# Finer hand-over between TensorE and ScalarE in the feed-forward phase, and an earlier query/key projection in the attention steps

A Trainium2 kernel in raw Bass, reviewed for correctness before it was run.

## The reference

~~~python
import numpy as np
import jax
import jax.numpy as jnp
def _softmax(x, axis=-1):
    return jax.nn.softmax(x, axis=axis)
def _gelu(x):
    return jax.nn.gelu(x, approximate=True)
def _silu(x):
    return jax.nn.silu(x)
def _sigmoid(x):
    return jax.nn.sigmoid(x)
def _layernorm(x, axis=-1, eps=1e-05):
    m = jnp.mean(x, axis=axis, keepdims=True)
    v = jnp.var(x, axis=axis, keepdims=True)
    return (x - m) / jnp.sqrt(v + eps)
def _scatter_add(tgt, idx, src, axis=0):
    return tgt.at[idx].add(src)
def _segment_sum(src, seg, n):
    return jax.ops.segment_sum(src, seg, n)
kernel_name = 'mk_decoder_preln_d1_seqx_r8_ffeecb'
def setup_inputs(seed: int=0):
    np.random.seed(seed)
    _w = jnp.asarray
    def _rec_inputs():
        import jax
        import jax.numpy as jnp
        _rk = jax.random.key(seed)
        x = -0.0002928 + 1 * jax.random.normal(jax.random.fold_in(_rk, 1), (8, 256, 128), jnp.float32)
        _lenS = 256 - jax.random.randint(jax.random.fold_in(_rk, 7), (8,), 0, max(1, 256 // 4) + 1, jnp.int32)
        _lenS2 = 256 - jax.random.randint(jax.random.fold_in(_rk, 8), (8,), 0, max(1, 256 // 4) + 1, jnp.int32)
        _ctx_1024P = jax.random.normal(jax.random.fold_in(_rk, 11), (8, 16, 128), jnp.float32)
        _ctx_1024c = jax.random.dirichlet(jax.random.fold_in(_rk, 511), 0.3 * jnp.ones((16,), jnp.float32), (8, 256))
        _ctx_1024t = jnp.einsum('bsk,bkd->bsd', _ctx_1024c, _ctx_1024P)
        _ctx_1024t = _ctx_1024t * jax.lax.rsqrt(jnp.mean(jnp.square(_ctx_1024t)) + 1e-12) * 0.953939
        ctx_1024 = -1.39393e-06 + 0.999914 * (_ctx_1024t + 0.3 * jax.random.normal(jax.random.fold_in(_rk, 611), (8, 256, 128), jnp.float32))
        _validS = jnp.arange(256)[None, :] < _lenS[:, None]
        _validS2 = jnp.arange(256)[None, :] < _lenS2[:, None]
        _causal = jnp.tril(jnp.ones((256, 256), dtype=bool))
        mask_BxS2_bf1 = jnp.ones((8, 256), dtype=bool)
        return (x, ctx_1024, mask_BxS2_bf1)
    x, ctx_1024, mask_BxS2_bf1 = _rec_inputs()
    def _L0_attn_setup():
        import jax, jax.numpy as jnp
        import numpy as np
        B, S, D = (1, 512, 128)
        H, W = (16, 64)
        HD = D // H
        key = jax.random.key(seed)
        k1, k2, k3 = jax.random.split(key, 3)
        x = jax.random.normal(k1, (B, S, D), dtype=jnp.float32)
        w_qkv = jax.random.normal(k2, (D, 3 * D), dtype=jnp.float32) * 0.02
        w_out = jax.random.normal(k3, (D, D), dtype=jnp.float32) * 0.02
        return {'x': x, 'w_qkv': w_qkv, 'w_out': w_out}
    _L0_attn_all = _L0_attn_setup()
    _L0_attn_in = {k: v for k, v in _L0_attn_all.items() if k in ('w_qkv', 'w_out')}
    del _L0_attn_all
    def _L0_xattn_setup():
        import jax, jax.numpy as jnp
        import numpy as np
        N_HEADS = 16
        D_MODEL = 128
        HEAD_DIM = D_MODEL // N_HEADS
        MASK_FILL = -100000000.0
        def _split_heads(x):
            B, S, _ = x.shape
            return x.reshape(B, S, N_HEADS, HEAD_DIM).transpose(0, 2, 1, 3)
        key = jax.random.key(seed)
        ks = jax.random.split(key, 12)
        B, L, P = (2, 256, 256)
        s = 1.0 / np.sqrt(D_MODEL).astype(np.float32)
        inp = {'q': jax.random.normal(ks[0], (B, L, D_MODEL), dtype=jnp.float32), 'k': jax.random.normal(ks[1], (B, P, D_MODEL), dtype=jnp.float32), 'v': jax.random.normal(ks[2], (B, P, D_MODEL), dtype=jnp.float32), 'attention_mask': jnp.ones((B, P), dtype=bool), 'Wq': jax.random.normal(ks[3], (D_MODEL, D_MODEL), dtype=jnp.float32) * s, 'bq': jnp.zeros((D_MODEL,), dtype=jnp.float32), 'Wk': jax.random.normal(ks[4], (D_MODEL, D_MODEL), dtype=jnp.float32) * s, 'bk': jnp.zeros((D_MODEL,), dtype=jnp.float32), 'Wv': jax.random.normal(ks[5], (D_MODEL, D_MODEL), dtype=jnp.float32) * s, 'bv': jnp.zeros((D_MODEL,), dtype=jnp.float32), 'Wo': jax.random.normal(ks[6], (D_MODEL, D_MODEL), dtype=jnp.float32) * s, 'bo': jnp.zeros((D_MODEL,), dtype=jnp.float32)}
        return inp
    _L0_xattn_all = _L0_xattn_setup()
    _L0_xattn_in = {k: v for k, v in _L0_xattn_all.items() if k in ('Wq', 'bq', 'Wk', 'bk', 'Wv', 'bv', 'Wo', 'bo')}
    del _L0_xattn_all
    def _L0_ffn_setup():
        import jax, jax.numpy as jnp
        import numpy as np
        B, S, D_MODEL, D_HIDDEN = (4, 256, 128, 512)
        def act_quant(x):
            scale = 127.0 / jnp.clip(jnp.max(jnp.abs(x), axis=-1, keepdims=True), 1e-05)
            return jnp.clip(jnp.round(x * scale), -128, 127) / scale
        def weight_quant(w):
            scale = 1.0 / jnp.clip(jnp.mean(jnp.abs(w)), 1e-05)
            return jnp.clip(jnp.round(w * scale), -1, 1) / scale
        def bit_linear(x, w):
            xq = x + jax.lax.stop_gradient(act_quant(x) - x)
            wq = w + jax.lax.stop_gradient(weight_quant(w) - w)
            return jnp.einsum('bsd,hd->bsh', xq, wq)
        def depthwise_conv1d(x_bcl, w, b):
            y = jax.lax.conv_general_dilated(x_bcl, w, window_strides=(1,), padding=[(1, 1)], dimension_numbers=('NCH', 'OIH', 'NCH'), feature_group_count=x_bcl.shape[1])
            return y + b[None, :, None]
        key = jax.random.key(seed)
        ks = jax.random.split(key, 5)
        lim1 = 1.0 / np.sqrt(D_MODEL)
        lim2 = 1.0 / np.sqrt(D_HIDDEN)
        limc = 1.0 / np.sqrt(3.0)
        return {'x': jax.random.normal(ks[0], (B, S, D_MODEL), dtype=jnp.float32), 'w1': jax.random.uniform(ks[1], (D_HIDDEN, D_MODEL), jnp.float32, -lim1, lim1), 'conv_w': jax.random.uniform(ks[2], (D_HIDDEN, 1, 3), jnp.float32, -limc, limc), 'conv_b': jax.random.uniform(ks[3], (D_HIDDEN,), jnp.float32, -limc, limc), 'w2': jax.random.uniform(ks[4], (D_MODEL, D_HIDDEN), jnp.float32, -lim2, lim2)}
    _L0_ffn_all = _L0_ffn_setup()
    _L0_ffn_in = {k: v for k, v in _L0_ffn_all.items() if k in ('w1', 'conv_w', 'conv_b', 'w2')}
    del _L0_ffn_all
    return {'x': x, 'ctx_1024': ctx_1024, 'mask_BxS2_bf1': mask_BxS2_bf1, 'L0_attn_w_qkv': _L0_attn_in['w_qkv'], 'L0_attn_w_out': _L0_attn_in['w_out'], 'L0_xattn_Wq': _L0_xattn_in['Wq'], 'L0_xattn_bq': _L0_xattn_in['bq'], 'L0_xattn_Wk': _L0_xattn_in['Wk'], 'L0_xattn_bk': _L0_xattn_in['bk'], 'L0_xattn_Wv': _L0_xattn_in['Wv'], 'L0_xattn_bv': _L0_xattn_in['bv'], 'L0_xattn_Wo': _L0_xattn_in['Wo'], 'L0_xattn_bo': _L0_xattn_in['bo'], 'L0_ffn_w1': _L0_ffn_in['w1'], 'L0_ffn_conv_w': _L0_ffn_in['conv_w'], 'L0_ffn_conv_b': _L0_ffn_in['conv_b'], 'L0_ffn_w2': _L0_ffn_in['w2']}
def reference(x, ctx_1024, mask_BxS2_bf1, L0_attn_w_qkv, L0_attn_w_out, L0_xattn_Wq, L0_xattn_bq, L0_xattn_Wk, L0_xattn_bk, L0_xattn_Wv, L0_xattn_bv, L0_xattn_Wo, L0_xattn_bo, L0_ffn_w1, L0_ffn_conv_w, L0_ffn_conv_b, L0_ffn_w2):
    import jax
    import jax.numpy as jnp
    def _L0_attn_ref(x, w_qkv, w_out):
        import jax, jax.numpy as jnp
        import numpy as np
        B, S, D = (1, 512, 128)
        H, W = (16, 64)
        HD = D // H
        b, s, d = x.shape
        qkv = x @ w_qkv
        q, k, v = jnp.split(qkv, 3, axis=-1)
        to_heads = lambda t: t.reshape(b, s, H, HD).transpose(0, 2, 1, 3)
        q, k, v = map(to_heads, (q, k, v))
        C = s // W
        qc = q.reshape(b, H, C, W, HD)
        kc = k.reshape(b, H, C, W, HD)
        vc = v.reshape(b, H, C, W, HD)
        zero = jnp.zeros_like(kc[:, :, :1])
        k_prev = jnp.concatenate([zero, kc[:, :, :-1]], axis=2)
        v_prev = jnp.concatenate([jnp.zeros_like(vc[:, :, :1]), vc[:, :, :-1]], axis=2)
        kcat = jnp.concatenate([k_prev, kc], axis=3)
        vcat = jnp.concatenate([v_prev, vc], axis=3)
        scores = jnp.einsum('bhcqd,bhckd->bhcqk', qc, kcat) / HD ** 0.5
        wq = jnp.arange(W)
        jk = jnp.arange(2 * W)
        ci = jnp.arange(C)
        causal = wq[:, None] + W >= jk[None, :]
        valid = ci[:, None, None] * W + jk[None, None, :] - W >= 0
        mask = causal[None] & valid
        scores = jnp.where(mask[None, None], scores, -jnp.inf)
        attn = jax.nn.softmax(scores, axis=-1)
        out = jnp.einsum('bhcqk,bhckd->bhcqd', attn, vcat)
        out = out.reshape(b, H, s, HD).transpose(0, 2, 1, 3).reshape(b, s, d)
        return out @ w_out
    def _L0_xattn_ref(q, k, v, attention_mask, Wq, bq, Wk, bk, Wv, bv, Wo, bo):
        import jax, jax.numpy as jnp
        import numpy as np
        N_HEADS = 16
        D_MODEL = 128
        HEAD_DIM = D_MODEL // N_HEADS
        MASK_FILL = -100000000.0
        def _split_heads(x):
            B, S, _ = x.shape
            return x.reshape(B, S, N_HEADS, HEAD_DIM).transpose(0, 2, 1, 3)
        qm = _split_heads(q @ Wq.T + bq)
        km = _split_heads(k @ Wk.T + bk)
        vm = _split_heads(v @ Wv.T + bv)
        scores = jnp.einsum('bnlh,bnph->bnlp', qm, km) / np.sqrt(HEAD_DIM).astype(np.float32)
        mask = attention_mask[:, None, None, :]
        scores = jnp.where(mask, scores, MASK_FILL)
        attn = jax.nn.softmax(scores, axis=-1)
        out = jnp.einsum('bnlp,bnph->bnlh', attn, vm)
        B, _, L, _ = out.shape
        out = out.transpose(0, 2, 1, 3).reshape(B, L, D_MODEL)
        return out @ Wo.T + bo
    def _L0_ffn_ref(x, w1, conv_w, conv_b, w2):
        import jax, jax.numpy as jnp
        import numpy as np
        B, S, D_MODEL, D_HIDDEN = (4, 256, 128, 512)
        def act_quant(x):
            scale = 127.0 / jnp.clip(jnp.max(jnp.abs(x), axis=-1, keepdims=True), 1e-05)
            return jnp.clip(jnp.round(x * scale), -128, 127) / scale
        def weight_quant(w):
            scale = 1.0 / jnp.clip(jnp.mean(jnp.abs(w)), 1e-05)
            return jnp.clip(jnp.round(w * scale), -1, 1) / scale
        def bit_linear(x, w):
            xq = x + jax.lax.stop_gradient(act_quant(x) - x)
            wq = w + jax.lax.stop_gradient(weight_quant(w) - w)
            return jnp.einsum('bsd,hd->bsh', xq, wq)
        def depthwise_conv1d(x_bcl, w, b):
            y = jax.lax.conv_general_dilated(x_bcl, w, window_strides=(1,), padding=[(1, 1)], dimension_numbers=('NCH', 'OIH', 'NCH'), feature_group_count=x_bcl.shape[1])
            return y + b[None, :, None]
        h = bit_linear(x, w1)
        h = depthwise_conv1d(h.transpose(0, 2, 1), conv_w, conv_b)
        h = h.transpose(0, 2, 1)
        h = jax.nn.silu(h)
        return bit_linear(h, w2)
    x = x + _L0_attn_ref(_layernorm(x, axis=-1), L0_attn_w_qkv, L0_attn_w_out)
    x = x + _L0_xattn_ref(_layernorm(x, axis=-1), ctx_1024, ctx_1024, mask_BxS2_bf1, L0_xattn_Wq, L0_xattn_bq, L0_xattn_Wk, L0_xattn_bk, L0_xattn_Wv, L0_xattn_bv, L0_xattn_Wo, L0_xattn_bo)
    x = x + _L0_ffn_ref(_layernorm(x, axis=-1), L0_ffn_w1, L0_ffn_conv_w, L0_ffn_conv_b, L0_ffn_w2)
    return x
_drawn_inputs = setup_inputs
def setup_inputs(seed=0):
    import zlib
    import numpy as np
    out = dict(_drawn_inputs(seed))
    spreads = {'L0_xattn_bq': (0.0, 0.399),
     'L0_xattn_bk': (0.0, 0.8),
     'L0_xattn_bv': (0.0, 0.1),
     'L0_xattn_bo': (0.0, 0.1)}
    factors = {'L0_attn_w_qkv': 7.703, 'L0_attn_w_out': 7.564}
    for name, (base, spread) in spreads.items():
        noise = np.random.default_rng([zlib.crc32(name.encode()), seed]).standard_normal(out[name].shape)
        drawn = base * np.exp(spread * noise) if base else spread * noise
        out[name] = jnp.asarray(drawn.astype(out[name].dtype))
    for name, factor in factors.items():
        out[name] = (out[name] * factor).astype(out[name].dtype)
    return out
~~~

## The kernel before

This version passed the check below.

Parts that the change does not touch are left out, as marked.

~~~python
from contextlib import ExitStack
import concourse.bass as bass
from concourse import mybir
F32 = mybir.dt.float32
BF16 = mybir.dt.bfloat16
U32 = mybir.dt.uint32
ACT = mybir.ActivationFunctionType
ALU = mybir.AluOpType
AX = mybir.AxisListType
P = 128
B, S, D = 8, 256, 128
TPB = S // P
H, HD = 16, 8
W = 64
CH = S // W
FH = 512
NB = FH // P
PAIRS = H // 2
SLOT = 64
MROW = 48
SETS = H // 4
VW = 32
SCALE = float(HD) ** -0.5
MASKED = -1.0e30
EPS = 1e-5
ROUND = 1.5 * 2.0 ** 23
QMAX = 127.0
TINY = 1e-5
RING = (6, 7)
Q_HIGH, Q_MID, Q_LOW = (0, 2, 3), (1, 4, 2), 3
K_HIGH, K_MID, K_LOW = (1, 1, 3), (0, 5, 2), 4
def decoder_kernel(nc, x, ctx_in, w_qkv, w_out, wq, bq, wk, bk, wv, bv, wo, bo, w1, conv_w, conv_b, w2, mask_in, out):
    with ExitStack() as ctx:
        def sb(name, shape, dt=F32):
            return ctx.enter_context(nc.sbuf_tensor(name, shape, dt))
        def sem(name):
            return ctx.enter_context(nc.semaphore(name))
        X = sb("X", [P, (B + 1) * TPB, D])
        CTX = sb("CTX", [P, (B + 1) * TPB, D])
        ps = ctx.enter_context(nc.psum_tensor("ps", [P, 8, 512], F32))
# ... lines 41 to 70 left out
        QT = sb("QT", [P, 2, PAIRS, 2, S], BF16)
        KT = sb("KT", [P, 2, PAIRS, W + S], BF16)
        V = sb("V", [P, 2, CH, H, VW])
# ... lines 74 to 91 left out
        rest = sb("rest", [P, 2, TPB * H, HD])
        def bank(n, dt=F32):
            return ps[:, n, :] if dt is F32 else ps[:, n, :].bitcast(dt)
        def tile_at(buf, b, t):
# ... lines 96 to 101 left out
        with nc.Block() as block:
# ... lines 103 to 116 left out
            def _(act):
# ... lines 118 to 120 left out
                with nc.allow_non_contiguous_dma(reason="512 biases, once"):
                    act.dma_start(cb_sb[:], conv_b.rearrange("(n p) -> p n", p=P)).then_inc(f_in, 16)
                act.wait_ge(s_wps, 1)
                nc.scalar.copy(wT[:].rearrange("p n d -> p (n d)"), bank(0)).then_inc(s_wT, 1)
            @block.gpsimd
            def _(g):
# ... lines 127 to 204 left out
            def _(pe):
# ... lines 206 to 210 left out
                pe.wait_ge(s_dc, 10)
                nc.tensor.matmul(bank(1)[:, 0:2], ones[:], wsum[:], start=True, stop=True).then_inc(s_sum, 1)
                pe.wait_ge(s_f, 1)
                nc.tensor.transpose(bank(1)[:, P:P + B * TPB], mask_f[:], identf[0:B * TPB, 0:B * TPB]).then_inc(s_wps, 1)
                pe.wait_ge(s_f, 1)
                for i in range(2):
# ... lines 217 to 225 left out
        def attention(cross):
            NS = 8 if cross else CH
            NM = 16 if cross else 8
# ... lines 229 to 247 left out
            def pe_program(pe):
# ... lines 249 to 301 left out
                def max_scores(b, p, i):
# ... lines 303 to 307 left out
                    if not (isinstance(b, int) and b == 0 and i < 2):
                        pe.wait_ge(m_max, NM * b + i - 1)
                    if cross:
                        t, j, pr0 = i % 2, i // 2 % 2, 2 * (i // 4)
# ... lines 312 to 315 left out
                    else:
                        t, j, pr0 = i // 4, i // 2 % 2, 4 * (i % 2)
                        nc.tensor.matmul(mb, identb[:], mask_q[:, t:t + 1, :].to_broadcast([P, 4, P]),
                                         start=True, stop=False, skip_group_check=True)
                        for u in range(4):
                            pr = pr0 + u
                            for cc in range(2):
                                k0 = W * (2 * t + cc)
                                last = nc.tensor.matmul(
                                    mb[W * cc:W * cc + W, u * P:(u + 1) * P],
                                    QT[:, p, pr, j, k0:k0 + W],
                                    KT[:, p, pr, k0:k0 + P],
                                    start=False, stop=(u == 3), skip_group_check=True)
                    last.then_inc(m_ps, 1)
                def max_turn(b, p, free):
                    pe.wait_ge(m_max, NM * b + NM)
                    for s_, v_ in free:
                        pe.wait_ge(s_, v_)
                    for t in range(TPB):
                        last = nc.tensor.transpose(ring(13, BF16)[0:H, t * P:(t + 1) * P], negm[:, t, :], identb[:])
                    last.then_inc(mT_ps, 1)
                def scores(b, p, g):
                    if g == 0:
                        pe.wait_ge(m_row, 32 * b + 32)
                    if not (isinstance(b, int) and b == 0 and g < 2):
                        pe.wait_ge(s_exp, NS * b + g - 1)
                    for i in range(2):
                        o = bank(2 * (g % 2) + i)
                        if cross:
                            last = nc.tensor.matmul(o, KT[:, p, g, W + i * P:W + (i + 1) * P], QT[:, p, g, :, :],
                                                    start=True, stop=True)
                        else:
                            nc.tensor.matmul(o, identb[:], mask_k[:, min(g, 1):min(g, 1) + 1, :].to_broadcast([P, 8, W]),
                                             start=True, stop=False, skip_group_check=True)
                            for u in range(4):
                                pr = 4 * i + u
                                last = nc.tensor.matmul(o[:, u * 2 * W:(u + 1) * 2 * W],
                                                        KT[:, p, pr, W * g:W * g + P],
                                                        QT[:, p, pr, :, W * g:W * g + W],
                                                        start=False, stop=(u == 3), skip_group_check=True)
                    last.then_inc(s_ps, 1)
                def pv(b, p, i, free):
# ... lines 358 to 400 left out
                def project(b, free):
# ... lines 402 to 404 left out
                    if cross:
                        nc.tensor.matmul(ring(8)[:, 0:TPB * D], onesb[:], bias3[:, 3:4, :].to_broadcast([P, TPB, D]),
                                         start=True, stop=False, skip_group_check=True)
                    for t in range(TPB):
                        last = nc.tensor.matmul(ring(8)[:, t * D:(t + 1) * D], oT[:, t * P:(t + 1) * P],
# ... lines 410 to 412 left out
                def step(b, p, fin, nxt):
                    q = 1 - p
                    if nxt:
                        stack_turn(b + 1, q, 0, [(o_done, 2 * b)] if fin else [(rest_done, b + 2)])
                        stack_turn(b + 1, q, 1, [(mT_sb, b + 1)])
                        stack_turn(b + 1, q, 2, [(qT_even, 2 * b + 3), (qT_odd, 2 * b + 3)])
                        stack_turn(b + 1, q, 3, [(kT_sb, 2 * b + 3)])
                    scores(b, p, 0)
                    if nxt:
                        v_project(b + 1, q, [(qT_even, 2 * b + 4), (qT_odd, 2 * b + 4)])
                    scores(b, p, 1)
                    if fin:
                        o_turn(b - 1, 0, [(kT_sb, 2 * b + 4)] if nxt else [(mT_sb, b + 1)])
                        o_turn(b - 1, 1, [(v_sb, b + 2)] if nxt else [])
                    m = 0
                    def maxes(count):
                        nonlocal m
                        if nxt:
                            for _ in range(count):
                                max_scores(b + 1, q, m)
                                m += 1
                    per = NM // 8
                    maxes(per)
                    if cross:
                        scores(b, p, 2)
                    maxes(per)
                    if fin:
                        oT_turn(b - 1, [(o_norm, 2 * b - 1)])
                    maxes(per)
                    if cross:
                        scores(b, p, 3)
                    if fin:
                        project(b - 1, [(o_norm, 2 * b)])
                    if nxt:
                        x_turn(b + 2, p, [(oT_sb, b)] if fin else [(kT_sb, 2 * b + 4)])
                    maxes(per)
                    scores(b, p, 4 if cross else 2)
                    if nxt:
                        qk_project(b + 2, p, [(y_done, b)] if fin else [(v_sb, b + 2)])
                    free = [(xT_sb, b + 3)] if nxt else [(oT_sb, b)]
                    pv(b, p, 0, free)
                    maxes(per)
                    if cross:
                        scores(b, p, 5)
                    pv(b, p, 1, free)
                    maxes(per)
                    scores(b, p, 6 if cross else 3)
                    maxes(per)
                    if cross:
                        scores(b, p, 7)
                    maxes(per)
                    free = [(rest_done, b + 3)] if nxt else [(y_done, b)]
                    pv(b, p, 2, free)
                    if nxt:
                        max_turn(b + 1, q, [(o_done, 2 * b + 1)])
                    pv(b, p, 3, free)
                x_turn(0, 0, [])
                qk_project(0, 0, [])
                stack_turn(0, 0, 0, [(rest_done, 1)])
                stack_turn(0, 0, 1, [(xT_sb, 1)])
                stack_turn(0, 0, 2, [(qT_even, 1), (qT_odd, 1)])
                stack_turn(0, 0, 3, [(kT_sb, 1)])
                v_project(0, 0, [(qT_even, 2), (qT_odd, 2)])
                x_turn(1, 1, [(kT_sb, 2)])
                qk_project(1, 1, [(v_sb, 1)])
                for i in range(NM):
                    max_scores(0, 0, i)
                max_turn(0, 0, [(xT_sb, 2)])
                step(0, 0, False, True)
                with pe.Fori(0, (B - 2) // 2) as k:
                    step(2 * k + 1, 1, True, True)
                    step(2 * k + 2, 0, True, True)
                step(B - 1, 1, True, False)
                o_turn(B - 1, 0, [])
                o_turn(B - 1, 1, [])
                oT_turn(B - 1, [])
                project(B - 1, [])
            def act_program(act):
                def x_copy(b, p):
                    act.wait_ge(xT_ps, b + 1)
                    if not (isinstance(b, int) and b < 2):
                        act.wait_ge(v_ps, b - 1)
                    if cross:
                        nc.scalar.copy(cT[:, p, :], ring(9)[:, S:2 * S])
                    nc.scalar.copy(xnT[:, p, W:W + S], ring(9)[:, 0:S]).then_inc(xT_sb, 1)
                def high_copy(b):
                    act.wait_ge(qk_ps, b + 1)
                    if not (isinstance(b, int) and b == 0):
                        act.wait_ge(highs, 2 * b)
                    nc.scalar.copy(high[:].rearrange("p a g c -> p (a g c)"), ring(10)).then_inc(high_done, 1)
                def q_copy(b, p, t):
                    act.wait_ge(st_ps, 4 * b + 2 * t + 1)
                    if t == 0 and not (isinstance(b, int) and b < 2):
                        act.wait_ge(s_ps, NS * (b - 1))
                    nc.scalar.copy(QT[0:SLOT, p, :, 0, t * P:(t + 1) * P],
                                   ring(2 * t, BF16)[0:SLOT].rearrange("p (r s) -> p r s", s=P)).then_inc(qT_even, 1)
                def v_copy(b, p):
                    act.wait_ge(v_ps, b + 1)
                    if not (isinstance(b, int) and b < 2):
                        act.wait_ge(pv_ps, 4 * (b - 1))
                    nw = TPB if cross else CH
                    nc.scalar.copy(V[:, p, 0:nw, :, 0:HD], ring(4)[:, 0:nw * D].rearrange("p (w h c) -> p w h c", w=nw, c=HD)).then_inc(v_sb, 1)
                def exp(b, g):
                    act.wait_ge(s_ps, NS * b + g + 1)
                    if not (isinstance(b, int) and b == 0):
                        act.wait_ge(pv_ps, 4 * (b - 1) + (g // 2 if cross else g) + 1)
                    k = 2 * (g % 2)
                    nc.scalar.activation(probs[:, g, :], ps[:, k:k + 2, :].rearrange("p a n -> p (a n)"), ACT.Exp,
                                         scale=SCALE).then_inc(s_exp, 1)
                def o_copy(b, i):
                    act.wait_ge(pv_ps, 4 * b + 2 * i + 2)
                    if not (isinstance(b, int) and b == 0):
                        act.wait_ge(ot_ps, 2 * b)
                    nc.scalar.copy(o_sb[:, i, :], ring(11 if i == 0 else 12)).then_inc(o_done, 1)
                def m_copy(b):
                    act.wait_ge(mT_ps, b + 1)
                    if not (isinstance(b, int) and b == 0):
                        act.wait_ge(m_row, 32 * b)
                    nc.scalar.copy(mT[:], ring(13, BF16)[0:H, 0:S]).then_inc(mT_sb, 1)
                def oT_copy(b):
                    act.wait_ge(oT_ps, b + 1)
                    nc.scalar.copy(oT[:], ring(7)[:, 0:S]).then_inc(oT_sb, 1)
                def step(b, p, fin, nxt):
                    q = 1 - p
                    if nxt:
                        q_copy(b + 1, q, 0)
                        q_copy(b + 1, q, 1)
                    exp(b, 0)
                    if nxt:
                        v_copy(b + 1, q)
                    exp(b, 1)
                    if cross:
                        exp(b, 2)
                    if fin:
                        oT_copy(b - 1)
                    if cross:
                        exp(b, 3)
                    if nxt:
                        x_copy(b + 2, p)
                    exp(b, 4 if cross else 2)
                    if nxt:
                        high_copy(b + 2)
                    if cross:
                        exp(b, 5)
                    o_copy(b, 0)
                    exp(b, 6 if cross else 3)
                    if cross:
                        exp(b, 7)
                    if nxt:
                        m_copy(b + 1)
                    o_copy(b, 1)
                x_copy(0, 0)
                high_copy(0)
                q_copy(0, 0, 0)
                q_copy(0, 0, 1)
                v_copy(0, 0)
                x_copy(1, 1)
                high_copy(1)
                m_copy(0)
                step(0, 0, False, True)
                with act.Fori(0, (B - 2) // 2) as k:
                    step(2 * k + 1, 1, True, True)
                    step(2 * k + 2, 0, True, True)
                step(B - 1, 1, True, False)
                oT_copy(B - 1)
            def vec_program(v):
                def x_stats(b, p):
                    if not (isinstance(b, int) and b < 2):
                        v.wait_ge(normed, b - 1)
                    for t in range(TPB):
# ... lines 583 to 586 left out
                def rest_make(b):
                    v.wait_ge(high_done, b + 1)
                    if not (isinstance(b, int) and b == 0):
                        v.wait_ge(low_done, 2 * b)
                    nc.vector.tensor_tensor(rest[:].rearrange("p a g c -> p (a g c)"), ring(10),
                                            high[:].rearrange("p a g c -> p (a g c)"), ALU.subtract).then_inc(rest_done, 1)
                def high_stack(b):
                    if not (isinstance(b, int) and b == 0):
                        v.wait_ge(st_ps, 4 * b)
                    for i, (stack, (first, by, count)) in enumerate(((q_stack, Q_HIGH), (k_stack, K_HIGH))):
                        dst = slots(stack, first, by, count)
                        nc.vector.tensor_copy(dst, repeated(high[:, i], count)).then_inc(highs, 1)
                def q_copy(b, p, t):
                    v.wait_ge(st_ps, 4 * b + 2 * t + 1)
                    if t == 0 and not (isinstance(b, int) and b < 2):
                        v.wait_ge(s_ps, NS * (b - 1))
                    nc.vector.tensor_copy(QT[SLOT:P, p, :, 1, t * P:(t + 1) * P],
                                          ring(2 * t, BF16)[SLOT:P].rearrange("p (r s) -> p r s", s=P)).then_inc(qT_odd, 1)
                def k_copy(b, p, t):
                    v.wait_ge(st_ps, 4 * b + 2 * t + 2)
                    if t == 0 and not (isinstance(b, int) and b < 2):
                        v.wait_ge(s_ps, NS * (b - 1))
                    nc.vector.tensor_copy(KT[:, p, :, W + t * P:W + (t + 1) * P],
                                          ring(2 * t + 1, BF16).rearrange("p (r s) -> p r s", s=P)).then_inc(kT_sb, 1)
                def max_take(b, i):
                    v.wait_ge(m_ps, NM * b + i + 1)
                    if i == 0 and not (isinstance(b, int) and b == 0):
                        v.wait_ge(mT_ps, b)
                    if cross:
                        t, j, pr0 = i % 2, i // 2 % 2, 2 * (i // 4)
                        o = negm[:, t, j * PAIRS + pr0:j * PAIRS + pr0 + 2]
                        src = bank(4 + i % 2).rearrange("p (r s) -> p r s", r=2)
                    else:
                        t, j, pr0 = i // 4, i // 2 % 2, 4 * (i % 2)
                        o = negm[:, t, j * PAIRS + pr0:j * PAIRS + pr0 + 4]
                        src = bank(4 + i % 2).rearrange("p (r s) -> p r s", r=4)
                    nc.vector.tensor_reduce(o, src, AX.X, ALU.max, negate=True).then_inc(m_max, 1)
                def norm(b, t):
                    v.wait_ge(ot_ps, 2 * b + t + 1)
                    src = ring(5 + t).rearrange("p (h c) -> p h c", c=VW)
                    nc.vector.reciprocal(rden[:, t, :], src[:, :, HD]).then_inc(rden_done, 1)
                    v.wait_ge(rden_done, 2 * b + t + 1)
                    nc.vector.tensor_tensor(heads(o_tok[:, t, :]), src[:, :, 0:HD],
                                            rden[:, t, :].unsqueeze(2).to_broadcast([P, H, HD]), ALU.mult).then_inc(o_norm, 1)
                def residual(b):
                    v.wait_ge(y_ps, b + 1)
                    dst = X[:, bass.ds(TPB * b, TPB), :]
                    nc.vector.tensor_tensor(dst, ring(8)[:, 0:TPB * D].rearrange("p (t d) -> p t d", t=TPB), dst,
                                            ALU.add).then_inc(y_done, 1)
                def step(b, p, fin, nxt):
                    q = 1 - p
                    if nxt:
                        x_stats(b + 2, p)
                        for t in range(TPB):
                            q_copy(b + 1, q, t)
                            k_copy(b + 1, q, t)
                    if fin:
                        norm(b - 1, 0)
                        norm(b - 1, 1)
                    per = NM // 8
                    if nxt:
                        for i in range(3 * per):
                            max_take(b + 1, i)
                    if fin:
                        residual(b - 1)
                    if nxt:
                        for i in range(3 * per, 5 * per):
                            max_take(b + 1, i)
                        rest_make(b + 2)
                        high_stack(b + 2)
                        for i in range(5 * per, NM):
                            max_take(b + 1, i)
                x_stats(0, 0)
                rest_make(0)
                high_stack(0)
                x_stats(1, 1)
                for t in range(TPB):
                    q_copy(0, 0, t)
                    k_copy(0, 0, t)
                rest_make(1)
                high_stack(1)
                for i in range(NM):
                    max_take(0, i)
                step(0, 0, False, True)
                with v.Fori(0, (B - 2) // 2) as k:
                    step(2 * k + 1, 1, True, True)
                    step(2 * k + 2, 0, True, True)
                step(B - 1, 1, True, False)
                norm(B - 1, 0)
                norm(B - 1, 1)
                residual(B - 1)
            def slots(stack, first, by, count):
                last = first + by * (count - 1)
                return stack[:, :, :].rearrange("p g (s c) -> p g s c", c=HD)[:, :, first:last + 1:by, :]
            def repeated(part, count):
                return part.unsqueeze(2).to_broadcast([P, TPB * H, count, HD])
            def pool_program(g):
                def normalise(b, p):
                    g.wait_ge(stats, 2 * b + 2)
                    if not (isinstance(b, int) and b < 2):
                        g.wait_ge(xT_ps, b - 1)
                    nc.gpsimd.tensor_tensor(ve[:, p, :], mv[:, p, :, 1], eps[:], ALU.add).then_inc(pool_ln, 1)
# ... lines 689 to 697 left out
                def split(b):
                    wait_apart(g, (rest_done, b + 1), *([] if isinstance(b, int) and b == 0 else [(st_ps, 4 * b)]))
                    if cross:
                        nc.gpsimd.tensor_tensor(k_stack[:, :, MROW + 1].rearrange("p (t h) -> p t h", t=TPB),
# ... lines 702 to 735 left out
            with nc.Block() as block:
# ... lines 737 to 755 left out
                def _(sp):
                    sync_program(sp)
        attention(False)
        attention(True)
        xs = sb("xs", [P, 2, TPB, D])
        xqT = sb("xqT", [P, 2, S + 2])
        xm = sb("xm", [P, 2, 4, TPB])
        xrs = sb("xrs", [P, 2, TPB])
        hid = sb("hid", [P, 2, NB, S])
        ab = sb("ab", [P, 2, 2, S])
        habs = sb("habs", [P, NB, S])
        ab2 = sb("ab2", [P, 2, S])
        hm = sb("hm", [P, 2, 4, TPB])
        hrs = sb("hrs", [P, 2, TPB])
        hv = sb("hv", [P, NB, S])
        hq = sb("hq", [P, 2, NB, S], BF16)
        ob = sb("ob", [P, 2, TPB, D])
        stats1, stats, pool_ln, normed = sem("f_bn_stats"), sem("f_stats"), sem("f_rstd_steps"), sem("f_normed")
        x_steps, x_scaled, xq_steps, x_quant = sem("f_x_max_steps"), sem("f_x_scales"), sem("f_xq_steps"), sem("f_x_quantised")
        xT_ps, xT_sb, up_ps, act_done = sem("f_x_turned"), sem("f_xT"), sem("f_up"), sem("f_silu")
        ab_steps, ab_ps, h_steps, h_scaled = sem("f_abs_steps"), sem("f_abs_turned"), sem("f_h_max_steps"), sem("f_h_scales")
        sp_ps, hv_done, hq_done = sem("f_scales_spread"), sem("f_h_scaled"), sem("f_h_quantised")
        down_ps, o_ready, padded = sem("f_down"), sem("f_out_ready"), sem("f_padded")
        o_sent = [sem(f"f_out_sent{i}") for i in range(2)]
        def early(b, n):
            return isinstance(b, int) and b < n
        with nc.Block() as block:
            @block.tensor
            def _(pe):
                def x_turn(b, p):
                    pe.wait_ge(x_quant, b + 1)
                    if not early(b, 1):
                        pe.wait_ge(xT_sb, b)
                    for t in range(TPB):
                        last = nc.tensor.transpose(bank(4)[:, t * P:(t + 1) * P], xs[:, p, t, :], identf[:])
                    last.then_inc(xT_ps, 1)
                def up(b, p, i):
                    if i == 0:
                        pe.wait_ge(xT_sb, b + 1)
                        if not early(b, 2):
                            pe.wait_ge(act_done, NB * (b - 1))
                    for n in (2 * i, 2 * i + 1):
                        for k in range(3):
                            last = nc.tensor.matmul(bank(2 * p + i)[:, (n % 2) * S:(n % 2 + 1) * S],
                                                    tapw[:, k, n * P:(n + 1) * P], xqT[:, p, k:k + S],
                                                    start=(k == 0), stop=(k == 2))
                    last.then_inc(up_ps, 1)
                def abs_turn(b, p):
                    pe.wait_ge(ab_steps, 3 * b + 3)
                    if not early(b, 1):
                        pe.wait_ge(h_steps, 3 * b)
                    for t in range(TPB):
                        last = nc.tensor.transpose(bank(5)[:, t * P:(t + 1) * P], ab2[:, p, t * P:(t + 1) * P], identf[:])
                    last.then_inc(ab_ps, 1)
                def spread(b, p):
                    pe.wait_ge(h_scaled, b + 1)
                    if not early(b, 1):
                        pe.wait_ge(hv_done, b)
                    for t in range(TPB):
                        last = nc.tensor.matmul(bank(6)[:, t * P:(t + 1) * P], hm[:, p, 3, t:t + 1].to_broadcast([P, P]),
                                                identf[:], start=True, stop=True)
                    last.then_inc(sp_ps, 1)
                def down(b, p):
                    pe.wait_ge(hq_done, b + 1)
                    if not early(b, 1):
                        pe.wait_ge(o_ready, TPB * b)
                    for t in range(TPB):
                        for n in range(NB):
                            last = nc.tensor.matmul(bank(7)[:, t * D:(t + 1) * D], hq[:, p, n, t * P:(t + 1) * P],
                                                    w2T[:, n, :], start=(n == 0), stop=(n == NB - 1))
                    last.then_inc(down_ps, 1)
                def step(b, p, nxt):
                    abs_turn(b, p)
                    if nxt:
                        up(b + 1, 1 - p, 0)
                    spread(b, p)
                    if nxt:
                        up(b + 1, 1 - p, 1)
                        x_turn(b + 2, p)
                    down(b, p)
                x_turn(0, 0)
                up(0, 0, 0)
                up(0, 0, 1)
                x_turn(1, 1)
                step(0, 0, True)
                with pe.Fori(0, (B - 2) // 2) as k:
                    step(2 * k + 1, 1, True)
                    step(2 * k + 2, 0, True)
                step(B - 1, 1, False)
            @block.scalar
            def _(act):
                def x_copy(b, p):
                    act.wait_ge(xT_ps, b + 1)
                    if early(b, 1):
                        act.wait_ge(padded, 1)
                    if not early(b, 2):
                        act.wait_ge(up_ps, 2 * (b - 1))
                    nc.scalar.copy(xqT[:, p, 1:S + 1], bank(4)[:, 0:S]).then_inc(xT_sb, 1)
                def silu(b, p):
                    for n in range(NB):
                        act.wait_ge(up_ps, 2 * b + n // 2 + 1)
                        if n == 0 and not early(b, 2):
                            act.wait_ge(hv_done, b - 1)
                        nc.scalar.activation(hid[:, p, n, :], bank(2 * p + n // 2)[:, (n % 2) * S:(n % 2 + 1) * S],
                                             ACT.Silu, bias=cb_sb[:, n:n + 1]).then_inc(act_done, 1)
                x_copy(0, 0)
                silu(0, 0)
                x_copy(1, 1)
                silu(1, 1)
                x_copy(2, 0)
                with act.Fori(0, (B - 2) // 2) as k:
                    silu(2 * k + 2, 0)
                    x_copy(2 * k + 3, 1)
                    silu(2 * k + 3, 1)
                    x_copy(2 * k + 4, 0)
            @block.vector
            def _(v):
                def x_stats(b, p):
                    if not early(b, 2):
                        v.wait_ge(normed, b - 1)
                    for t in range(TPB):
                        nc.vector.bn_stats(bnst[:, p, t, :], tile_at(X, b, t)).then_inc(stats1, 1)
                    for t in range(TPB):
                        wait_apart(v, (stats1, 2 * b + t + 1))
                        nc.vector.bn_aggr(mv[:, p, t, :], bnst[:, p, t, :]).then_inc(stats, 1)
                def scales(mx, rs, b, p, steps, done, unit):
                    v.wait_ge(steps, 3 * b + 1)
                    nc.vector.tensor_scalar(mx[:, p, 1, :], mx[:, p, 0, :], TINY, None, ALU.max).then_inc(steps, 1)
                    v.wait_ge(steps, 3 * b + 2)
                    nc.vector.reciprocal(mx[:, p, 2, :], mx[:, p, 1, :]).then_inc(steps, 1)
                    nc.vector.tensor_scalar(rs[:, p, :], mx[:, p, 1, :], 1.0 / QMAX, unit, ALU.mult, ALU.mult)
                    v.wait_ge(steps, 3 * b + 3)
                    nc.vector.tensor_scalar(mx[:, p, 3, :], mx[:, p, 2, :], QMAX, None, ALU.mult).then_inc(done, 1)
                def x_scales(b, p):
                    v.wait_ge(normed, b + 1)
                    if not early(b, 2):
                        v.wait_ge(x_quant, b - 1)
                    nc.vector.tensor_reduce(xm[:, p, 0, :], xn[:, p], AX.X, ALU.max,
                                            apply_absolute_value=True).then_inc(x_steps, 1)
                    scales(xm, xrs, b, p, x_steps, x_scaled, 1.0)
                def abs_max(b, p):
                    v.wait_ge(act_done, NB * b + NB)
                    nc.vector.tensor_scalar(habs[:].bitcast(U32), hid[:, p].bitcast(U32), 0x7FFFFFFF, None,
                                            ALU.bitwise_and).then_inc(ab_steps, 1)
                    v.wait_ge(ab_steps, 3 * b + 1)
                    nc.vector.tensor_tensor(ab[:, p], habs[:, 0:2, :], habs[:, 2:4, :], ALU.max).then_inc(ab_steps, 1)
                    v.wait_ge(ab_steps, 3 * b + 2)
                    if not early(b, 2):
                        v.wait_ge(ab_ps, b - 1)
                    nc.vector.tensor_tensor(ab2[:, p], ab[:, p, 0, :], ab[:, p, 1, :], ALU.max).then_inc(ab_steps, 1)
                def h_scales(b, p):
                    v.wait_ge(ab_ps, b + 1)
                    if not early(b, 2):
                        v.wait_ge(sp_ps, b - 1)
                    nc.vector.tensor_reduce(hm[:, p, 0, :], bank(5)[:, 0:S].rearrange("p (t s) -> p t s", t=TPB), AX.X,
                                            ALU.max, apply_absolute_value=True).then_inc(h_steps, 1)
                    scales(hm, hrs, b, p, h_steps, h_scaled, wsc[:, 1:2])
                def quantise(b, p):
                    v.wait_ge(sp_ps, b + 1)
                    if not early(b, 1):
                        v.wait_ge(hq_done, b)
                    nc.vector.tensor_tensor(hv[:], hid[:, p], bank(6)[:, 0:S].unsqueeze(1).to_broadcast([P, NB, S]),
                                            ALU.mult).then_inc(hv_done, 1)
                    v.wait_ge(hv_done, b + 1)
                    if not early(b, 2):
                        v.wait_ge(down_ps, b - 1)
                    nc.vector.tensor_scalar(hq[:, p], hv[:], ROUND, ROUND, ALU.add, ALU.subtract).then_inc(hq_done, 1)
                def finish(b, p, sent):
                    v.wait_ge(down_ps, b + 1)
                    if not early(b, 2):
                        v.wait_ge(o_sent[p], 16 * sent)
                    for t in range(TPB):
                        nc.vector.scalar_tensor_tensor(out=ob[:, p, t, :], in0=bank(7)[:, t * D:(t + 1) * D],
                                                       scalar=hrs[:, p, t:t + 1], in1=tile_at(X, b, t),
                                                       op0=ALU.mult, op1=ALU.add).then_inc(o_ready, 1)
                def step(b, p, nxt, sent):
                    abs_max(b, p)
                    if nxt:
                        x_stats(b + 2, p)
                    h_scales(b, p)
                    if nxt:
                        x_scales(b + 2, p)
                    quantise(b, p)
                    finish(b, p, sent)
                nc.vector.memset(xqT[:, :, 0:1], 0.0)
                nc.vector.memset(xqT[:, :, S + 1:S + 2], 0.0).then_inc(padded, 1)
                x_stats(0, 0)
                x_scales(0, 0)
                x_stats(1, 1)
                x_scales(1, 1)
                step(0, 0, True, 0)
                with v.Fori(0, (B - 2) // 2) as k:
                    step(2 * k + 1, 1, True, k + 1)
                    step(2 * k + 2, 0, True, k + 1)
                step(B - 1, 1, False, B // 2)
            @block.gpsimd
            def _(g):
                def normalise(b, p):
                    g.wait_ge(stats, 2 * b + 2)
                    if not early(b, 2):
                        g.wait_ge(x_scaled, b - 1)
                    nc.gpsimd.tensor_tensor(ve[:, p, :], mv[:, p, :, 1], eps[:], ALU.add).then_inc(pool_ln, 1)
# ... lines 958 to 962 left out
                    nc.gpsimd.tensor_tensor(xn[:, p], xc[:, p], rstd[:, p, :].unsqueeze(2).to_broadcast([P, TPB, D]),
                                            ALU.mult).then_inc(normed, 1)
                    wait_apart(g, (x_scaled, b + 1), (normed, b + 1), *([] if early(b, 2) else [(xT_ps, b - 1)]))
                    for t in range(TPB):
                        nc.gpsimd.tensor_scalar(xs[:, p, t, :], xn[:, p, t, :], xm[:, p, 3, t:t + 1], ROUND,
# ... lines 968 to 991 left out
_INS = ['x', 'ctx_1024', 'L0_attn_w_qkv', 'L0_attn_w_out', 'L0_xattn_Wq', 'L0_xattn_bq', 'L0_xattn_Wk', 'L0_xattn_bk',
        'L0_xattn_Wv', 'L0_xattn_bv', 'L0_xattn_Wo', 'L0_xattn_bo', 'L0_ffn_w1', 'L0_ffn_conv_w', 'L0_ffn_conv_b',
        'L0_ffn_w2', 'mask_BxS2_bf1']
def kernel(**inputs):
# ... lines 996 to 1001 left out
    for name in _INS:
# ... lines 1003 to 1006 left out
        args.append(nc.dram_tensor(f"in_{name}_dram", a.shape, _mybir.dt.from_np(a.dtype), kind="ExternalInput").ap())
    args.append(nc.dram_tensor("out_dram", (B, S, D), F32, kind="ExternalOutput").ap())
# ... lines 1009 to 1011 left out
~~~

## The change

In both attention phases, the projection of the batch two ahead is issued one slot earlier. `high_copy` on ScalarE and `rest_make`/`high_stack` on VectorE move with it, so the stacks for the next step are ready sooner. In the feed-forward phase, `up` and `silu` are cut from bank-sized pairs into four blocks, each with its own `up_ps` increment, so ScalarE can start after the first 128 hidden channels. Block 0 of the batch two ahead is computed at the end of each step but the last.

~~~diff
--- before.py
+++ after.py
@@ -445,11 +445,11 @@
                         project(b - 1, [(o_norm, 2 * b)])
                     if nxt:
                         x_turn(b + 2, p, [(oT_sb, b)] if fin else [(kT_sb, 2 * b + 4)])
                     maxes(per)
+                    if nxt:
+                        qk_project(b + 2, p, [(y_done, b)] if fin else [(v_sb, b + 2)])
                     scores(b, p, 4 if cross else 2)
-                    if nxt:
-                        qk_project(b + 2, p, [(y_done, b)] if fin else [(v_sb, b + 2)])
                     free = [(xT_sb, b + 3)] if nxt else [(oT_sb, b)]
                     pv(b, p, 0, free)
                     maxes(per)
                     if cross:
@@ -548,11 +548,11 @@
                     if cross:
                         exp(b, 3)
                     if nxt:
                         x_copy(b + 2, p)
+                    if nxt:
+                        high_copy(b + 2)
                     exp(b, 4 if cross else 2)
-                    if nxt:
-                        high_copy(b + 2)
                     if cross:
                         exp(b, 5)
                     o_copy(b, 0)
                     exp(b, 6 if cross else 3)
@@ -649,13 +649,13 @@
                             max_take(b + 1, i)
                     if fin:
                         residual(b - 1)
                     if nxt:
-                        for i in range(3 * per, 5 * per):
+                        for i in range(3 * per, 4 * per):
                             max_take(b + 1, i)
                         rest_make(b + 2)
                         high_stack(b + 2)
-                        for i in range(5 * per, NM):
+                        for i in range(4 * per, NM):
                             max_take(b + 1, i)
                 x_stats(0, 0)
                 rest_make(0)
                 high_stack(0)
@@ -788,18 +788,17 @@
                         pe.wait_ge(xT_sb, b)
                     for t in range(TPB):
                         last = nc.tensor.transpose(bank(4)[:, t * P:(t + 1) * P], xs[:, p, t, :], identf[:])
                     last.then_inc(xT_ps, 1)
-                def up(b, p, i):
-                    if i == 0:
+                def up(b, p, n):
+                    if n == 0:
                         pe.wait_ge(xT_sb, b + 1)
                         if not early(b, 2):
                             pe.wait_ge(act_done, NB * (b - 1))
-                    for n in (2 * i, 2 * i + 1):
-                        for k in range(3):
-                            last = nc.tensor.matmul(bank(2 * p + i)[:, (n % 2) * S:(n % 2 + 1) * S],
-                                                    tapw[:, k, n * P:(n + 1) * P], xqT[:, p, k:k + S],
-                                                    start=(k == 0), stop=(k == 2))
+                    for k in range(3):
+                        last = nc.tensor.matmul(bank(2 * p + n // 2)[:, (n % 2) * S:(n % 2 + 1) * S],
+                                                tapw[:, k, n * P:(n + 1) * P], xqT[:, p, k:k + S],
+                                                start=(k == 0), stop=(k == 2))
                     last.then_inc(up_ps, 1)
                 def abs_turn(b, p):
                     pe.wait_ge(ab_steps, 3 * b + 3)
                     if not early(b, 1):
@@ -823,52 +822,61 @@
                         for n in range(NB):
                             last = nc.tensor.matmul(bank(7)[:, t * D:(t + 1) * D], hq[:, p, n, t * P:(t + 1) * P],
                                                     w2T[:, n, :], start=(n == 0), stop=(n == NB - 1))
                     last.then_inc(down_ps, 1)
-                def step(b, p, nxt):
+                def step(b, p, nxt, after):
+                    q = 1 - p
                     abs_turn(b, p)
                     if nxt:
-                        up(b + 1, 1 - p, 0)
+                        up(b + 1, q, 1)
                     spread(b, p)
                     if nxt:
-                        up(b + 1, 1 - p, 1)
+                        up(b + 1, q, 2)
+                        up(b + 1, q, 3)
+                    if after:
                         x_turn(b + 2, p)
                     down(b, p)
+                    if after:
+                        up(b + 2, p, 0)
                 x_turn(0, 0)
-                up(0, 0, 0)
-                up(0, 0, 1)
+                for n in range(NB):
+                    up(0, 0, n)
                 x_turn(1, 1)
-                step(0, 0, True)
+                up(1, 1, 0)
+                step(0, 0, True, True)
                 with pe.Fori(0, (B - 2) // 2) as k:
-                    step(2 * k + 1, 1, True)
-                    step(2 * k + 2, 0, True)
-                step(B - 1, 1, False)
+                    step(2 * k + 1, 1, True, True)
+                    step(2 * k + 2, 0, True, True)
+                step(B - 1, 1, False, False)
             @block.scalar
             def _(act):
                 def x_copy(b, p):
                     act.wait_ge(xT_ps, b + 1)
                     if early(b, 1):
                         act.wait_ge(padded, 1)
                     if not early(b, 2):
-                        act.wait_ge(up_ps, 2 * (b - 1))
+                        act.wait_ge(up_ps, NB * (b - 1))
                     nc.scalar.copy(xqT[:, p, 1:S + 1], bank(4)[:, 0:S]).then_inc(xT_sb, 1)
-                def silu(b, p):
-                    for n in range(NB):
-                        act.wait_ge(up_ps, 2 * b + n // 2 + 1)
-                        if n == 0 and not early(b, 2):
-                            act.wait_ge(hv_done, b - 1)
-                        nc.scalar.activation(hid[:, p, n, :], bank(2 * p + n // 2)[:, (n % 2) * S:(n % 2 + 1) * S],
-                                             ACT.Silu, bias=cb_sb[:, n:n + 1]).then_inc(act_done, 1)
+                def silu(b, p, n):
+                    act.wait_ge(up_ps, NB * b + n + 1)
+                    if n == 0 and not early(b, 2):
+                        act.wait_ge(hv_done, b - 1)
+                    nc.scalar.activation(hid[:, p, n, :], bank(2 * p + n // 2)[:, (n % 2) * S:(n % 2 + 1) * S],
+                                         ACT.Silu, bias=cb_sb[:, n:n + 1]).then_inc(act_done, 1)
+                def step(b, p):
+                    for n in range(1, NB):
+                        silu(b + 1, 1 - p, n)
+                    x_copy(b + 2, p)
+                    silu(b + 2, p, 0)
                 x_copy(0, 0)
-                silu(0, 0)
+                for n in range(NB):
+                    silu(0, 0, n)
                 x_copy(1, 1)
-                silu(1, 1)
-                x_copy(2, 0)
+                silu(1, 1, 0)
+                step(0, 0)
                 with act.Fori(0, (B - 2) // 2) as k:
-                    silu(2 * k + 2, 0)
-                    x_copy(2 * k + 3, 1)
-                    silu(2 * k + 3, 1)
-                    x_copy(2 * k + 4, 0)
+                    step(2 * k + 1, 1)
+                    step(2 * k + 2, 0)
             @block.vector
             def _(v):
                 def x_stats(b, p):
                     if not early(b, 2):
~~~

## The check

The check is the build for the chip, then a run in the instruction-level simulator with its race detector on. The run must end, and the outputs must be finite and agree with the reference within bounds. The ways it can end:

A. it passes
B. a data race: two accesses to the same memory (SBUF, PSUM or DRAM) that nothing orders, a PSUM bank conflict among them
C. a semaphore race: a wait that different increments can meet, or an increment or clear that is not ordered with a wait and can change what the wait sees
D. deadlock or hang: instructions wait on each other for ever, whether the build finds the cycle, the simulator stops, or the run times out
E. NaN or inf turns up in an output or on the way
F. wrong values: finite, but they differ from the reference by more than the check allows
G. a read of memory that was never written or still holds another tile's data, or an access out of bounds
H. the build refuses the kernel: no space, an operand or instruction that the hardware rules do not allow, or a check of the builder such as low-precision accumulation
I. the chip stops the program with an error

## The review, before the run

**Attention reorder: deadlock.** `qk_project(b + 2)` now precedes `scores(b, p, 4 if cross else 2)`, and `high_copy(b + 2)` precedes the matching `exp`.
- The projection waits for `y_done >= b`. `residual(b - 1)` supplies it after `3 * per` max_takes and after `project(b - 1)`, both of which PE has already fed.
- PE has issued `4 * per` maxes before the projection, and VectorE now takes exactly `4 * per` before `rest_make`. With `per = 2`, the last of them (i = 7) waits for six takes, all ahead of `residual`.
- The fifth group waits for at most `4 * per` takes (i = 9 waits for 8), which are ahead of `rest_make`.
- `high_copy` needs `qk_ps`, and nothing PE does before the projection needs the delayed `exp`.

No cycle is found.

**Attention buffers.**
- Bank 6 (`ring(8)`, then `ring(10)`) is still guarded by `y_done`, or by `v_sb` in step 0.
- `high` is guarded by `highs`, and `rest` by `low_done`.
- The stacks are guarded by `st_ps >= 4 * (b + 2)`, met by the turns at the top of the step.
- `pv(b, p, 2)` still waits for `rest_done`.

These are safe.

**Feed-forward counts.**
- `up_ps` now rises four per batch. `silu` waits for `NB * b + n + 1`, and `x_copy` for `NB * (b - 1)`, which means all of `up(b - 2)`. Both match.
- PE produces all blocks of batches 0 to 7, plus `up(8, 0, 0)` from `step(6, 0, True, True)`. ScalarE consumes the same set, ending in `silu(8, 0, 0)`.
- Batch 8 is the spare tile, already carried through `x_copy` in the old version. The extra silu writes `hid[:, 0, 0]` only after `hv_done >= 7`, when `quantise(6)` has read it.
- Block 0 waits for `act_done >= NB * (b - 1)`, so both banks of that parity are drained before reuse.

**Feed-forward waits.** `up(b + 2, p, 0)` needs `x_copy(b + 2)`, whose own waits need only `up(b)` complete and `x_turn(b + 2)`; it also stands behind blocks 1 to 3 of `silu(b + 1)` on ScalarE, whose `up` blocks PE issues before `x_turn(b + 2)`. `silu(b + 2, p, 0)` needs `quantise(b)`, whose `spread(b)` is already issued. No cycle.

**Feed-forward PSUM, the doubtful place.** Blocks n and n+1 of a pair share one bank: `bank(2 * p + n // 2)[:, (n % 2) * S:(n % 2 + 1) * S]`. S is 256 fp32, so two blocks fill the 2 KiB bank.

The old code wrote both halves before one `up_ps` increment, and `silu` waited for the pair, so ScalarE never read a bank PE was still writing. Now block 0's increment releases `silu(b, p, 0)` to read columns 0–255. `up(b, p, 1)` writes columns 256–511 of the same bank on all 128 partitions and waits for nothing, because its waits sit under `if n == 0:`.

- Prologue: `for n in range(NB): up(0, 0, n)` issues block 1 right behind block 0. `up_ps = 1` starts the ScalarE read of bank 0 while PE writes bank 0.
- Every step: `up(b + 1, q, 2)` and `up(b + 1, q, 3)` are back to back on bank `2q + 1`, and `silu(b + 1, q, 2)` needs only the first.
- Blocks 0 and 1 in steady state: `abs_turn(b)` between them implies only `act_done >= 4b + 4`. `silu(b + 1, q, 0)` is increment 4b + 5, so it is unordered with `up(b + 1, q, 1)`.

The Trainium skill's PSUM page says a TensorE write and a ScalarE read in one bank and quadrant collide even on disjoint columns, and that synchronisation must go by bank. Disjoint addresses therefore do not close this. The visible steady-state code elsewhere keeps whole banks apart, or splits partitions at 64 as the two `q_copy` readers do.

**Numerics.** `start=True` on the second block clears the bank's written bits, not its data, and the first group is already finished. The sums are unchanged, so wrong values are not the expected first symptom.

The least trusted place is `up`/`silu` sharing a bank with a per-half hand-over. The remaining doubt is whether the detector judges PSUM by bank or only by bytes.

A 0.13, B 0.79, C 0.02, D 0.03, E 0.005, F 0.01, G 0.005, H 0.005, I 0.005.

Forecast: B

## The result

The version failed with a data race.

~~~text
PsumBankConflict: PSUM bank conflict (core 0): Activation READ(ps) and the earlier PE WRITE(ps) both use PSUM bank 0, partitions 0-31, and nothing orders them: the earlier instruction is PE instruction #3005 and engine Activation is only synchronized with PE instructions through #3002. Two engines may not access one 2048-byte PSUM bank within the same 32-partition quadrant at the same time, reads included and whether or not their bytes overlap (here partitions 0-127 on PE and 0-127 on Activation): the bank is one single-ported RAM per partition and the hardware does not arbitrate. On trn2 the NEFF runs to completion and NRT reports TRAINIUM_NC_ERROR_TYPE_PSUM_COLLISION (NRT_EXEC_COMPLETED_WITH_ERR, code 1004), a colliding read can return corrupted data and a colliding Activation or DVE write is mostly dropped; measured for every pairing of a PE write, an Activation read or write and a DVE read or write in one block, clean across quadrants and across banks. Order the two with a semaphore wait, or put them on different banks. (neuron-cc's scheduler fences such pairs, in a pass concourse does not run; Tile serializes the accesses to each PSUM bank.)
Prior Instruction I-4151 :  PE Matmult out=[dt.float32@ps_set+256:[[4096, 128], [1, 256]]] in=[dt.float32@xqT_set+2:[[516, 128], [1, 256]], dt.float32@tapw_set+1152:[[1536, 128], [1, 128]]] start_tensor_calc=False stop_tensor_calc=True tile_size=(128, 128) tile_position=(0, 0)  update:S[f_up]++1
Current Instruction I-4330 : ACT Activation wait:S[f_up]>=1 out=[dt.float32@hid_set:[[2048, 128], [1, 256]]] in=[dt.float32@ps_set:[[4096, 128], [1, 256]], dt.float32@cb_sb_set:[[4, 128], [1, 1]], 1, 0] func=ActivationFunctionType.Silu  update:S[f_silu]++1
~~~

## The repair

A later version passed the same check. Against the failing version:

~~~diff
--- before.py
+++ after.py
@@ -786,22 +786,22 @@
                     pe.wait_ge(x_quant, b + 1)
                     if not early(b, 1):
                         pe.wait_ge(xT_sb, b)
                     for t in range(TPB):
                         last = nc.tensor.transpose(bank(4)[:, t * P:(t + 1) * P], xs[:, p, t, :], identf[:])
                     last.then_inc(xT_ps, 1)
                 def up(b, p, n):
                     if n == 0:
                         pe.wait_ge(xT_sb, b + 1)
-                        if not early(b, 2):
-                            pe.wait_ge(act_done, NB * (b - 1))
+                    if not early(b, 1):
+                        pe.wait_ge(act_done, NB * (b - 1) + n + 1)
                     for k in range(3):
-                        last = nc.tensor.matmul(bank(2 * p + n // 2)[:, (n % 2) * S:(n % 2 + 1) * S],
+                        last = nc.tensor.matmul(bank(n)[:, 0:S],
                                                 tapw[:, k, n * P:(n + 1) * P], xqT[:, p, k:k + S],
                                                 start=(k == 0), stop=(k == 2))
                     last.then_inc(up_ps, 1)
                 def abs_turn(b, p):
                     pe.wait_ge(ab_steps, 3 * b + 3)
                     if not early(b, 1):
                         pe.wait_ge(h_steps, 3 * b)
                     for t in range(TPB):
                         last = nc.tensor.transpose(bank(5)[:, t * P:(t + 1) * P], ab2[:, p, t * P:(t + 1) * P], identf[:])
@@ -854,19 +854,19 @@
                     if early(b, 1):
                         act.wait_ge(padded, 1)
                     if not early(b, 2):
                         act.wait_ge(up_ps, NB * (b - 1))
                     nc.scalar.copy(xqT[:, p, 1:S + 1], bank(4)[:, 0:S]).then_inc(xT_sb, 1)
                 def silu(b, p, n):
                     act.wait_ge(up_ps, NB * b + n + 1)
                     if n == 0 and not early(b, 2):
                         act.wait_ge(hv_done, b - 1)
-                    nc.scalar.activation(hid[:, p, n, :], bank(2 * p + n // 2)[:, (n % 2) * S:(n % 2 + 1) * S],
+                    nc.scalar.activation(hid[:, p, n, :], bank(n)[:, 0:S],
                                          ACT.Silu, bias=cb_sb[:, n:n + 1]).then_inc(act_done, 1)
                 def step(b, p):
                     for n in range(1, NB):
                         silu(b + 1, 1 - p, n)
                     x_copy(b + 2, p)
                     silu(b + 2, p, 0)
                 x_copy(0, 0)
                 for n in range(NB):
                     silu(0, 0, n)
~~~

## Which parts matter

Each of these was run through the same check:

- only the part of the repair at lines 795 to 798 (from `if not early(b, 2):`) of the failing version: failed with a data race ("PsumBankConflict: PSUM bank conflict (core 0): PE WRITE(ps) and the earlier Activation READ(ps) both use PSUM bank 2, partitions 0-31, and nothing orders them: the earlier instruction is Activation instruction #265 and engine PE is only synchronized with Activation instructions through #264. Two engines may not access one 2048-byte PSUM bank within the same 32-partition quadrant at the same time, reads included and whether or not their bytes overlap (here partitions 0-127 on Activation and 0-127 on PE): the bank is one single-ported RAM per partition and")
- only the part of the repair at lines 863 to 863 (from `nc.scalar.activation(hid[:, p, n, :], bank(2 * p + n // 2)[:, (n % 2) `) of the failing version: failed with a data race, as before

## Why

**The lines.** The old `up` filled both halves of a bank and then raised `up_ps` once. `silu` waited for that pair. The change makes each 256-column block its own call with its own increment, and `silu` now waits with `act.wait_ge(up_ps, NB * b + n + 1)`. The address stayed `bank(2 * p + n // 2)[:, (n % 2) * S:(n % 2 + 1) * S]`, so blocks 0 and 1 still share a 2 KiB bank, and so do blocks 2 and 3.

**How the message comes about.**
- The ACT instruction waits for `S[f_up]>=1` and reads `ps_set` from offset 0. That wait value is only possible for b = 0, n = 0, so it is `silu(0, 0, 0)`.
- The PE instruction writes `ps_set+256` with weights at `tapw_set+1152`. Since 1152 = 2 · 512 + 1 · 128, it is tap k = 2 of block n = 1. The input at `xqT_set+2` agrees. It is the last matmul of `up(0, 0, 1)`, and its increment is the second.
- Each block has three matmuls. The wait for 1 orders ScalarE after block 0, "through #3002". Block 1 then takes #3003 to #3005.
- `up(0, 0, 1)` follows `up(0, 0, 0)` in the prologue with no wait, because both waits sit under `if n == 0:`.

So TensorE may write columns 256–511 of bank 0 while ScalarE reads columns 0–255 of it, on the same partitions.

The same pattern repeats inside the steps. `up(b + 1, q, 2)` and `up(b + 1, q, 3)` run back to back on one bank. `up(b + 1, q, 1)` has no order against `silu(b + 1, q, 0)`. No run shows these as a first failure.

**What the repair does.** Both `up` and `silu` move to `bank(n)[:, 0:S]`. Each block of a batch then has a bank to itself, and ScalarE reading block n never meets TensorE writing block n + 1 in the same bank. This removes the overlap itself; it does not merely quiet the checker.

The two address changes belong together, and the part runs show it:
- With only the `silu` line changed, `up` still packs two blocks into bank 0, and the check failed as before.
- With only the `up` part changed (its wait and its address together), the check failed on bank 2, with PE writing after an Activation read. By count this fits `up(1, 1, 2)`, now in bank 2, against `silu(1, 1, 0)`, still reading `bank(2 * p + n // 2)` = 2. PE is ordered through `x_copy(1, 1)` by `xT_sb`, and `silu(1, 1, 0)` is the next ScalarE instruction. The message prints only numbers (#264, #265), so this identification rests on counting.

**The new wait.** With `bank(n)` the two parities share banks 0 to 3, since 4 to 7 are taken by `x_turn`, `abs_turn`, `spread` and `down`. Batch b must therefore not overwrite block n before `silu(b - 1, ., n)` has read it. `pe.wait_ge(act_done, NB * (b - 1) + n + 1)` says exactly that.

By the code the order already existed. `up(b, p, 0)` waits for `xT_sb >= b + 1`, and `x_copy(b)` stands after all of `silu(b - 1)` in ScalarE's program. Whether the repair would pass with the old wait is not run. The new wait without the new address is not run either. It skips batch 0, so by the code the reported conflict would remain.

**Not involved.** The repair leaves these parts of the change as they were, and the repaired version passes:
- the earlier `qk_project` and `high_copy`;
- the shifted `max_take` ranges;
- the `NB`-based counts;
- the step rotation and the spare batch-8 block.

## On a chip

The fault is real on the chip too, where the two accesses overlap in time: the Trainium skill's page "PSUM — Partial Sum Buffer" reports that a TensorE write and a ScalarE read on one bank and quadrant raise `PSUM_COLLISION` even on disjoint columns, that the run ends with status 1004, and that colliding reads mostly get wrong data. Here that data would be `silu`'s input. How often the two overlap in this kernel on a chip is not run.

## The review in hindsight

The review was right. The deciding step was to compare the unit of hand-over with the unit of conflict: the old increment covered a whole bank, the new one covers half, and the address expression had not changed. From there it asked what stops the next write to that bank, and found that block 1 "waits for nothing, because its waits sit under `if n == 0:`".

It named the prologue pair that the tool then reported: `up_ps = 1` releasing the read of bank 0 while block 1 is written.

It did not let the disjoint columns close the question. Its stated remaining doubt was whether the detector judges by bank or by bytes, and the message settles that: "whether or not their bytes overlap".

Its clearing of the attention reorder is borne out, since the repair leaves that part alone and passes. The steady-state conflicts it lists follow from the counts, though no run shows them separately. No real flaw stands out.

## What to carry to other kernels

When a hand-over between TensorE and a reader is made finer, check whether the producer can still write to the same PSUM bank and 32-partition quadrant while the piece is being read, because disjoint columns of a bank do not make the accesses safe. For each increment, ask which instruction next touches that bank on the producing engine and what it waits for. If blocks are moved to separate banks, move the writer's and the reader's address expressions together: here either side alone still raced. Then recheck what orders the next batch's reuse of each bank.
